# A change to a kernel

A Trainium2 kernel in raw Bass. Each change is traced through the code before it is run; then its result is given, and at the end why.

## The inputs

From the reference program:

~~~python
kernel_name = 'mk_adaln_d1_jaxref_r8_40eb1a'
~~~

The reference program's inputs, by name, type and shape:

~~~text
L0_attn_x: float32 [4, 1024, 128]
L0_attn_Wq: float32 [128, 1024]
L0_attn_bq: float32 [1024]
L0_attn_Wkv: float32 [128, 256]
L0_attn_bkv: float32 [256]
L0_attn_Wo: float32 [1024, 128]
L0_ffn_Wr: float32 [128, 32]
L0_ffn_br: float32 [32]
L0_ffn_Wg_s: float32 [128, 64]
L0_ffn_bg_s: float32 [64]
L0_ffn_Wu_s: float32 [128, 64]
L0_ffn_bu_s: float32 [64]
L0_ffn_Wd_s: float32 [64, 128]
L0_ffn_bd_s: float32 [128]
L0_ffn_Wg: float32 [32, 128, 64]
L0_ffn_bg: float32 [32, 64]
L0_ffn_Wu: float32 [32, 128, 64]
L0_ffn_bu: float32 [32, 64]
L0_ffn_Wd: float32 [32, 64, 128]
L0_ffn_bd: float32 [32, 128]
L0_c: float32 [4, 128]
L0_wmod: float32 [128, 768]
~~~

## The kernel

This version passes the check below. Parts that the changes do not touch are left out, as marked.

~~~python
import math
from contextlib import ExitStack
import numpy as np
import concourse.bass as bass
from concourse import mybir
F32 = mybir.dt.float32
F32R = mybir.dt.float32r
BF16 = mybir.dt.bfloat16
ALU = mybir.AluOpType
ACT = mybir.ActivationFunctionType
AX_X = mybir.AxisListType.X
P = 128
BATCH, TOKENS = 4, 1024
BLOCKS = TOKENS // P
HEADS = 8
HALF = 512
TILES = TOKENS // HALF
EXPERTS, INNER, TOP = 32, 64, 8
PAIRS = EXPERTS // 2
UNITS = PAIRS + 1
LN_EPS = 1e-5
MASKED = -1e30
SCALE = 1.0 / math.sqrt(P)
HI, LO = 0, 1
SHIFT_A, SCALE_A, GATE_A, SHIFT_F, SCALE_F, GATE_F = range(6)
PASSES = ((HI, HI), (LO, HI), (HI, LO))
ORDER = [3, 2, 1, 0, 7, 6, 5, 4]
PLACE = [ORDER.index(i) for i in range(BLOCKS)]
STEPS = [(0, j) for j in range(4)] + [(1, j) for j in range(8)]
NSTEP = len(STEPS)
PROB_AT = [P * i * (i + 1) // 2 for i in range(BLOCKS + 1)]
PE_A = [("project", 0), ("apply_prev", 10), ("apply_prev", 11), ("score", 7), ("turn", 0), ("score", 6), ("turn", 1),
        ("apply", 0), ("score", 5), ("turn", 2), ("apply", 1), ("score", 4), ("turn", 3), ("apply", 2)]
PE_B = [("score", 3), ("apply", 3), ("score", 2), ("turn", 4), ("turn", 5), ("project", 1), ("score", 1), ("turn", 6),
        ("apply", 4), ("score", 0), ("turn", 7), ("apply", 5), ("turn", 8), ("apply", 6), ("turn", 9),
        ("apply", 7), ("turn", 10), ("apply", 8), ("turn", 11), ("apply", 9)]
DVE_A = [("query", 0), ("out_prev", 1), ("max", 7), ("low", 0), ("max", 6), ("low", 1), ("inverse", 7), ("max", 5),
         ("inverse", 6), ("low", 2), ("max", 4), ("inverse", 5), ("low", 3), ("inverse", 4)]
DVE_B = [("max", 3), ("out", 0), ("max", 2), ("inverse", 3), ("low", 4), ("inverse", 2), ("max", 1),
         ("low", 5), ("query", 1), ("inverse", 1), ("max", 0), ("low", 6), ("inverse", 0)] + [
    ("low", s) for s in range(7, NSTEP)]
ACT_A = [("out_prev", 1), ("high", 0), ("exp", 7), ("high", 1), ("exp", 6), ("high", 2), ("exp", 5), ("high", 3),
         ("exp", 4)]
ACT_B = [("out", 0), ("exp", 3), ("high", 4), ("exp", 2), ("high", 5), ("exp", 1), ("high", 6), ("exp", 0)] + [
    ("high", s) for s in range(7, NSTEP)]
POOL_A = [("weights", 0), ("query", 0), ("norm", 7), ("norm", 6), ("norm", 5), ("norm", 4)]
POOL_B = [("norm", 3), ("norm", 2), ("query", 1), ("norm", 1), ("norm", 0)]
NEXT_HEAD = {("project", 0), ("project", 1), ("query", 0), ("query", 1), ("weights", 0)} | {
    (w, i) for w in ("score", "max", "exp", "inverse", "norm") for i in range(4)}
PE_TAIL = [("apply", 3), ("turn", 4), ("turn", 5), ("turn", 6), ("apply", 4), ("turn", 7), ("apply", 5),
           ("turn", 8), ("apply", 6), ("turn", 9), ("apply", 7), ("x", 0), ("turn", 10), ("apply", 8), ("x", 1),
           ("turn", 11), ("apply", 9), ("apply", 10), ("apply", 11), ("wo", 0), ("keys", 0), ("keys", 1),
           ("project", 0), ("values", 0), ("values", 1), ("project", 1), ("wo", 1), ("y", 0), ("score", 3),
           ("score", 2), ("wo", 2), ("score", 1), ("score", 0), ("y", 1)]
DVE_TAIL = [("stats", 0), ("out", 0), ("low", 4), ("low", 5), ("stats", 1), ("low", 6), ("aggregate", 0), ("low", 7),
            ("x", 0), ("low", 8), ("x", 1), ("low", 9), ("low", 10), ("low", 11), ("out", 1), ("k_sum", 0), ("k_sum", 1), ("query", 0),
            ("k_low", 0), ("k_low", 1), ("query", 1), ("v_low", 0), ("v_low", 1), ("y", 0), ("max", 3), ("max", 2),
            ("inverse", 3), ("inverse", 2), ("max", 1), ("max", 0), ("inverse", 1), ("inverse", 0), ("y", 1)]
ACT_TAIL = [("out", 0), ("high", 4), ("high", 5), ("high", 6), ("high", 7), ("high", 8), ("x", 0), ("high", 9),
            ("x", 1), ("high", 10), ("high", 11), ("out", 1), ("y", 0), ("k_high", 0), ("k_high", 1),
            ("v_high", 0), ("v_high", 1), ("exp", 3), ("exp", 2), ("y", 1), ("exp", 1), ("exp", 0)]
POOL_TAIL = [("rstd", 0), ("weights", 0), ("x", 0), ("x", 1), ("query", 0), ("query", 1), ("weights", 1), ("norm", 3), ("norm", 2),
             ("norm", 1), ("norm", 0)]
OLD_ROW = {"turn", "apply", "wo", "low", "high", "out"}
RING = 3
CHUNKS = [(0, 1), (1, 3), (3, 9), (9, UNITS)]
LAG = 2
def bass_adaln_attention_moe(nc, x_in, Wq, bq, Wkv, bkv, Wo, Wr, br, Wg_s, bg_s, Wu_s, bu_s, Wd_s, bd_s,
                             Wg, bg, Wu, bu, Wd, bd, c_in, wmod_in, eye_in, pe_in, mask_in, pick_in, out):
    with ExitStack() as ctx:
        def sb(name, shape, dt=F32):
            return ctx.enter_context(nc.sbuf_tensor(name, shape, dt))
        def psum(name, shape):
            return ctx.enter_context(nc.psum_tensor(name, shape, F32))
        def sem(name):
            return ctx.enter_context(nc.semaphore(name))
# ... lines 77 to 87 left out
        wo_hl = sb("wo_hl", [P, 2, HEADS, P], F32R)
# ... lines 89 to 107 left out
        yT = sb("yT", [P, 2, HALF])
# ... lines 109 to 132 left out
        oT_hl = arena[:, :].rearrange("p (a h t) -> p a h t", a=2, h=HEADS)
        w3_hl = arena[:, 0:6 * UNITS * P].rearrange("p (a m u n) -> p a m u n", a=2, m=3, u=UNITS)
        xn = yT[:, :, :].rearrange("p u (k e) -> p (u k) e", e=P)
        wo = qT[:, :].rearrange("p (h e) -> p h e", h=HEADS)
# ... lines 137 to 145 left out
        pick_raw = [wq[0:2 * EXPERTS, :, :], wo[0:2 * EXPERTS, :, :]]
        pick = qT_hl[0:2 * EXPERTS, :, :].rearrange("p a (u n) -> p (a u) n", n=P)
        turned = [psum("turned0", [P, HALF]), psum("turned1", [P, HALF])]
        mixed = psum("mixed", [P, HALF])
        project = psum("project", [P, HALF])
        scores = [psum("scores0", [P, 2 * HALF]), psum("scores1", [P, 2 * HALF])]
        y_ps = [mixed[:], scores[0][:, HALF:]]
        gate_ps = turned
        acc_ps = mixed
        misc_ps = project
        up_ps = [scores[0][:, 0:HALF], scores[0][:, HALF:]]
        weight_ps = [scores[1][:, 0:HALF], scores[1][:, HALF:]]
        mod_in = sem("mod_in")
# ... lines 159 to 186 left out
        q_sum = sem("q_sum")
# ... lines 188 to 198 left out
        o_high = sem("o_high")
        o_split = sem("o_split")
        y_mm = sem("y_mm")
        y_done = sem("y_done")
# ... lines 203 to 210 left out
        rstd2_done = sem("rstd2_done")
        xn2_done = sem("xn2_done")
# ... lines 213 to 236 left out
        CREDIT = 2
        def f32(ap):
            return ap.bitcast(F32)
        def row(b):
            return bass.ds(b, 1)
        def wait_apart(engine, loaded, count, *waits):
            known = [(signal, value if isinstance(value, int) else engine.to_reg(value)) for signal, value in waits]
            engine.wait_ge(loaded, count)
            for signal, value in known:
                engine.wait_ge(signal, value)
        def split3(pe, to, left, right, first=True, last=True):
            for n, (a, c) in enumerate(PASSES):
                mm = pe.matmul(to, left[a], right[c], start=first and n == 0, stop=last and n == 2)
            return mm
        def hl(ap, *at):
            return [ap[(slice(None), part) + at] for part in (HI, LO)]
        def is_first(t):
            return isinstance(t, int) and t == 0
# ... lines 255 to 294 left out
        ATTN_IN = 16 * 8
        FFN_IN = 16 * 15
        @block.gpsimd
        def _(pool):
# ... lines 299 to 310 left out
            def weights(n, h):
                pool.tensor_copy(wq_hl[:, HI, :], wq[:, row(h), :].rearrange("p a d -> p (a d)")).then_inc(wq_high, 1)
                wait_apart(pool, attn_in, ATTN_IN, (wq_high, n + 1))
                pool.tensor_tensor(wq_hl[:, LO, :], wq[:, row(h), :].rearrange("p a d -> p (a d)"),
                                   f32(wq_hl[:, HI, :]), ALU.subtract).then_inc(wq_split, 1)
            def query(n, u):
                at = slice(u * HALF, (u + 1) * HALF)
                wait_apart(pool, attn_in, ATTN_IN, (q_sum, CREDIT + 2 * n + u + 1))
                pool.tensor_scalar(qT_hl[:, HI, at], qT[:, at], 1.0, 1.0, ALU.mult, ALU.mult).then_inc(q_high, 1)
                pool.wait_ge(q_high, 2 * n + u + 1)
                pool.tensor_tensor(qT_hl[:, LO, at], qT[:, at], f32(qT_hl[:, HI, at]), ALU.subtract).then_inc(q_split, 1)
            def norm(n, i):
                wait_apart(pool, attn_in, ATTN_IN, (inverted, BLOCKS * n + PLACE[i] + 1))
                at = slice(PROB_AT[i], PROB_AT[i + 1])
                pool.tensor_scalar(probs[:, at], probs[:, at], rtotal[:, i:i + 1], 1.0, ALU.mult, ALU.mult)\
                    .then_inc(normed, 1)
            def segment(todo, n, h, more):
                for what, i in todo:
                    if (what, i) in NEXT_HEAD:
                        if more:
                            {"weights": lambda n, i: weights(n, h + 1), "norm": norm, "query": query}[what](n + 1, i)
                    else:
                        norm(n, i)
            def rstd_of(b):
                wait_apart(pool, attn_in, ATTN_IN, (ln_step, b * 3 + 3))
                pool.tensor_tensor(rstd[:], var_eps[:], minus_half[:], ALU.pow).then_inc(rstd_done, 1)
            def split_x(b, u):
                at = slice(u * HALF, (u + 1) * HALF)
                wait_apart(pool, attn_in, ATTN_IN, (hT_done, b * 2 + u + 1))
                pool.tensor_scalar(hT_hl[:, HI, at], hT[:, at], 1.0, 1.0, ALU.mult, ALU.mult).then_inc(hT_high, 1)
                pool.wait_ge(hT_high, b * 2 + u + 1)
                pool.tensor_tensor(hT_hl[:, LO, at], hT[:, at], f32(hT_hl[:, HI, at]), ALU.subtract)\
                    .then_inc(hT_split, 1)
            def prepare(b):
                for what, i in POOL_TAIL:
                    if what == "rstd":
                        rstd_of(b)
                    elif what == "x":
                        split_x(b, i)
                    elif what == "weights":
                        weights(b * HEADS + i, i)
                    else:
                        {"norm": norm, "query": query}[what](b * HEADS, i)
            def heads(b):
                first = b * HEADS
                segment(POOL_A[1:], first, 0, True)
                with pool.Fori(0, HEADS - 2) as h:
                    segment(POOL_B, first + h, h, True)
                    segment(POOL_A, first + (h + 1), h + 1, True)
                segment(POOL_B, first + (HEADS - 2), HEADS - 2, True)
                segment(POOL_A, first + (HEADS - 1), HEADS - 1, False)
# ... lines 362 to 370 left out
            def rstd2(t):
                wait_apart(pool, ffn_in, FFN_IN, (ln2_step, t * 3 + 3))
                pool.tensor_tensor(rstd[:, 0:4], var_eps[:, 0:4], minus_half[:, 0:4], ALU.pow).then_inc(rstd2_done, 1)
            def split_x2(t, r):
                wait_apart(pool, ffn_in, FFN_IN, (x2_done, t + 1))
                pool.tensor_scalar(x2T_hl[:, HI, r, :], x2T[:, r, :], 1.0, 1.0, ALU.mult, ALU.mult).then_inc(x2_high, 1)
                pool.wait_ge(x2_high, t + 1)
                pool.tensor_tensor(x2T_hl[:, LO, r, :], x2T[:, r, :], f32(x2T_hl[:, HI, r, :]), ALU.subtract)\
                    .then_inc(x2_split, 1)
            def split_hidden(g, r):
                wait_apart(pool, ffn_in, FFN_IN, (down_mm, CREDIT + g - 1), (hidden, g + 1))
                pool.tensor_scalar(act_hl[:, HI, r, :], hf[:, r, :], 1.0, 1.0, ALU.mult, ALU.mult).then_inc(act_high, 1)
                pool.wait_ge(act_high, g + 1)
                pool.tensor_tensor(act_hl[:, LO, r, :], hf[:, r, :], f32(act_hl[:, HI, r, :]), ALU.subtract)\
                    .then_inc(act_split, 1)
            def tile_body(b, u, more):
                t = b * TILES + u
                for p in range(UNITS):
                    split_hidden(t * UNITS + p, (u + p) % 2)
                    if more and p == 4:
                        rstd2(t + 1)
                    if more and p == 7:
                        split_x2(t + 1, (u + 1) % 2)
            rstd2(0)
            split_x2(0, 0)
            with pool.Fori(0, BATCH - 1) as b:
                tile_body(b, 0, True)
                tile_body(b, 1, True)
# ... lines 399 to 401 left out
        def _(dve):
# ... lines 403 to 416 left out
            dve.tensor_copy(mod[:].rearrange("p b j -> p j b"),
                            project[:, 0:6 * BATCH].rearrange("p (j b) -> p j b", j=6)).then_inc(dve_setup, 1)
            dve.wait_ge(dve_setup, 4)
            gates = list(enumerate((GATE_A, GATE_F)))
            for k, j in gates:
                last = dve.tensor_scalar(sign[:, k, :], mod[:, :, j], 0.0, 2.0, ALU.is_ge, ALU.mult)
            last.then_inc(dve_setup, 1)
            dve.wait_ge(dve_setup, 5)
            for k, j in gates:
                last = dve.scalar_tensor_tensor(floor[:, k, :], sign[:, k, :], -1.0, mod[:, :, j], ALU.add, ALU.mult)
            last.then_inc(dve_setup, 1)
            dve.wait_ge(dve_setup, 6)
            dve.tensor_scalar(floor[:], floor[:], 0.25, None, ALU.max).then_inc(dve_setup, 1)
# ... lines 430 to 432 left out
            for j in (SCALE_A, SCALE_F):
                last = dve.tensor_scalar(mod[:, :, j], mod[:, :, j], 1.0, None, ALU.add)
            last.then_inc(dve_setup, 1)
            dve.wait_ge(dve_setup, 8)
            def query(n, u):
                at = slice(u * HALF, (u + 1) * HALF)
                dve.wait_ge(q_split, CREDIT + 2 * n + u - 1)
                dve.wait_ge(q_mm, 2 * n + u + 1)
                return at
            def query_of(n, h, u):
                at = query(n, u)
                dve.scalar_tensor_tensor(qT[:, at], project[:], bqT[:, row(h)], peT[:, at], ALU.add, ALU.add)\
                    .then_inc(q_sum, 1)
            def maximum(n, i):
                k = PLACE[i]
                dve.wait_ge(score_mm, BLOCKS * n + k + 1)
                dve.tensor_reduce(nmax[:, i:i + 1], scores[k % 2][:, 0:P * (i + 1)], AX_X, ALU.max, negate=True)\
                    .then_inc(max_done, 1)
            def inverse(n, i):
                dve.wait_ge(exp_done, BLOCKS * n + PLACE[i] + 1)
                dve.reciprocal(rtotal[:, i:i + 1], total[:, i:i + 1]).then_inc(inverted, 1)
            def low(n, s):
                u, j = STEPS[s]
                at = slice(P * max(j - 4 * u, 0), HALF)
                dve.wait_ge(p_high, NSTEP * n + s + 1)
                dve.tensor_tensor(pT_hl[:, LO, s % RING, at], turned[s % 2][:, at], f32(pT_hl[:, HI, s % RING, at]),
                                  ALU.subtract).then_inc(p_split, 1)
            def out_low(n, h, u):
                at = slice(u * HALF, (u + 1) * HALF)
                dve.wait_ge(o_high, 2 * n + u + 1)
                dve.scalar_tensor_tensor(oT_hl[:, LO, row(h), at].rearrange("p a t -> p (a t)"), mixed[:], bkvT[:, 1:2],
                                         f32(oT_hl[:, HI, row(h), at].rearrange("p a t -> p (a t)")),
                                         ALU.add, ALU.subtract).then_inc(o_split, 1)
# ... lines 466 to 482 left out
            def statistics(b, u):
                if u == 0:
                    dve.tensor_copy(ln_mod[:], mod[:, row(b), SHIFT_A:SCALE_A + 1].rearrange("p a j -> p (a j)"))
                for k in range(4 * u, 4 * u + 4):
                    last = dve.bn_stats(stats[:, k, :], x[:, row(b * BLOCKS + k), :].rearrange("p a e -> p (a e)"))
                if u == 1:
                    last.then_inc(ln_step, 1)
            def aggregate(b):
                wait_apart(dve, x_first, 16, (ln_step, b * 3 + 1))
                for k in range(BLOCKS):
                    last = dve.bn_aggr(mv[:, k, :], stats[:, k, :])
                last.then_inc(ln_step, 1)
                dve.wait_ge(ln_step, b * 3 + 2)
                dve.tensor_scalar(var_eps[:], mv[:, :, 1], LN_EPS, None, ALU.add).then_inc(ln_step, 1)
            def normalise(b, u):
                if u == 0:
                    dve.wait_ge(rstd_done, b + 1)
                for k in range(4 * u, 4 * u + 4):
                    last = dve.tensor_scalar(xn[:, k, :], x[:, row(b * BLOCKS + k), :].rearrange("p a e -> p (a e)"),
                                             mv[:, k, 0:1], rstd[:, k:k + 1], ALU.subtract, ALU.mult)
                last.then_inc(xn_done, 1)
            def key_sum(b, u):
                at = slice(u * HALF, (u + 1) * HALF)
                dve.wait_ge(k_mm, b * 2 + u + 1)
                dve.scalar_tensor_tensor(kT[:, at], scores[0][:, at], bkvT[:, 0:1], peT[:, at], ALU.add, ALU.add)\
                    .then_inc(k_sum, 1)
            def key_low(b, u):
                at = slice(u * HALF, (u + 1) * HALF)
                dve.wait_ge(k_high, b * 2 + u + 1)
                dve.scalar_tensor_tensor(kT_hl[:, LO, at], kT[:, at], SCALE, f32(kT_hl[:, HI, at]),
                                         ALU.mult, ALU.subtract).then_inc(k_split, 1)
            def value_low(b, u):
                at = slice(u * HALF, (u + 1) * HALF)
                dve.wait_ge(v_high, b * 2 + u + 1)
                dve.tensor_tensor(v_hl[:, LO, at], turned[u][:], f32(v_hl[:, HI, at]), ALU.subtract)\
                    .then_inc(v_split, 1)
            def add_attention(b, u):
                dve.wait_ge(y_turned, b * 2 + u + 1)
                rows = x[:, bass.ds(b * BLOCKS + 4 * u, 4), :]
                dve.tensor_tensor(rows, y_ps[u].rearrange("p (k e) -> p k e", k=4), rows, ALU.add)\
                    .then_inc(x1_done, 1)
            def turn_row(b, old, new):
                n = (b + 1) * HEADS - 1
                if old:
                    dve.tensor_copy(cur[:, GATE_A:GATE_A + 1], mod[:, row(b), GATE_A:GATE_A + 1].rearrange("p a j -> p (a j)"))
                for what, i in DVE_TAIL:
                    if not (old if what in OLD_ROW or what == "y" else new):
                        continue
                    if what == "stats":
                        statistics(b + 1, i)
                    elif what == "aggregate":
                        aggregate(b + 1)
                    elif what == "query":
                        query_of(n + 1, 0, i)
                    elif what == "out":
                        out_low(n, HEADS - 1, i)
                    elif what in ("max", "inverse"):
                        {"max": maximum, "inverse": inverse}[what](n + 1, i)
                    elif what == "low":
                        low(n, i)
                    elif what == "y":
                        add_attention(b, i)
                    else:
                        {"x": normalise, "k_sum": key_sum, "k_low": key_low, "v_low": value_low}[what](b + 1, i)
            def heads(b):
                first = b * HEADS
                segment(DVE_A, first, 0, True, False)
                with dve.Fori(0, HEADS - 2) as h:
                    segment(DVE_B, first + h, h, True, True)
                    segment(DVE_A, first + (h + 1), h + 1, True, True)
                segment(DVE_B, first + (HEADS - 2), HEADS - 2, True, True)
                segment(DVE_A, first + (HEADS - 1), HEADS - 1, False, True)
# ... lines 555 to 562 left out
            def stats2(t, b):
                dve.wait_ge(x1_done, CREDIT + 2 * BATCH)
                dve.tensor_copy(ln_mod[:], mod[:, row(b), SHIFT_F:SCALE_F + 1].rearrange("p a j -> p (a j)"))
                for k in range(4):
                    last = dve.bn_stats(stats[:, k, :], x[:, row(t * 4 + k), :].rearrange("p a e -> p (a e)"))
                last.then_inc(ln2_step, 1)
                wait_apart(dve, ffn_in, FFN_IN, (ln2_step, t * 3 + 1))
                for k in range(4):
                    last = dve.bn_aggr(mv[:, k, :], stats[:, k, :])
                last.then_inc(ln2_step, 1)
                dve.wait_ge(ln2_step, t * 3 + 2)
                dve.tensor_scalar(var_eps[:, 0:4], mv[:, 0:4, 1], LN_EPS, None, ALU.add).then_inc(ln2_step, 1)
            def normalise2(t):
                dve.wait_ge(rstd2_done, t + 1)
                for k in range(4):
                    last = dve.tensor_scalar(xn[:, k, :], x[:, row(t * 4 + k), :].rearrange("p a e -> p (a e)"),
                                             mv[:, k, 0:1], rstd[:, k:k + 1], ALU.subtract, ALU.mult)
                last.then_inc(xn2_done, 1)
            def add_br(t):
                dve.wait_ge(logit_mm, t + 1)
                for k in range(4):
                    last = dve.tensor_tensor(lg[:, k, :], misc_ps[:, k * EXPERTS:(k + 1) * EXPERTS], br_rows[:], ALU.add)
                last.then_inc(logit_done, 1)
            def route(t):
                wait_apart(dve, ffn_in, FFN_IN, (aff_done, t + 1))
                for k in range(4):
                    last = dve.max(top[:, k, :], aff[:, k, :])
                last.then_inc(route_step, 1)
                wait_apart(dve, ffn_in, FFN_IN, (route_step, t * 4 + 1))
                for k in range(4):
                    dve.match_replace(rest[:, k, :], top[:, k, :], aff[:, k, :], 0.0)
                dve.tensor_reduce(top_sum[:], top[:], AX_X, ALU.add).then_inc(route_step, 1)
                dve.wait_ge(route_step, t * 4 + 2)
                dve.tensor_tensor(chosen[:], aff[:], rest[:], ALU.subtract)
                dve.tensor_scalar(top_eps[:], top_sum[:], 1e-9, None, ALU.add).then_inc(route_step, 1)
                dve.wait_ge(route_step, t * 4 + 3)
                dve.reciprocal(top_inv[:], top_eps[:]).then_inc(route_step, 1)
                dve.wait_ge(route_step, t * 4 + 4)
                for k in range(4):
                    for c in range(2):
                        last = dve.tensor_scalar(weight2[:, k, c * EXPERTS:(c + 1) * EXPERTS], chosen[:, k, :],
                                                 top_inv[:, k:k + 1], None, ALU.mult)
                last.then_inc(weight_done, 1)
            def split_weight(t, r):
                dve.wait_ge(weight_turned, t + 1)
                dve.tensor_copy(weightT[:, r, :], misc_ps[0:2 * EXPERTS, :]).then_inc(weight_high, 1)
                dve.wait_ge(weight_high, t + 1)
                dve.tensor_tensor(weightT[EXPERTS:, r, :], misc_ps[EXPERTS:2 * EXPERTS, :],
                                  f32(weightT[EXPERTS:, r, :]), ALU.subtract).then_inc(weight_split, 1)
            def hidden_of(t, p, r):
                g = t * UNITS + p
                dve.wait_ge(silu_done, g + 1)
                dve.wait_ge(up_mm, g + 1)
                if p == PAIRS:
                    dve.wait_ge(act_split, CREDIT + g - 1)
                    dve.scalar_tensor_tensor(hf[:, r, :], up_ps[r], b2[:, 1, p:p + 1], gs[:, r, :], ALU.add, ALU.mult)\
                        .then_inc(hidden, 1)
                    return
                dve.scalar_tensor_tensor(prod[:, r, :], up_ps[r], b2[:, 1, p:p + 1], gs[:, r, :], ALU.add, ALU.mult)\
                    .then_inc(prod_done, 1)
                dve.wait_ge(act_split, CREDIT + g - 1)
                dve.wait_ge(prod_done, t * PAIRS + p + 1)
                dve.tensor_tensor(hf[:, r, :], prod[:, r, :], weight_ps[r], ALU.mult).then_inc(hidden, 1)
            def gate_of(b):
                dve.wait_ge(y2_done, b * TILES + 1)
                dve.tensor_copy(cur[:, GATE_F:], mod[:, row(b), GATE_F:].rearrange("p a j -> p (a j)"))
                dve.tensor_tensor(gate_bds[:], mod[:, row(b), GATE_F:].rearrange("p a j -> p (a j)"), bds[:], ALU.mult)\
                    .then_inc(gate_cur, 1)
            def add_out(t):
                dve.wait_ge(y2_turned, t + 1)
                rows = x[:, bass.ds(t * 4, 4), :]
                dve.tensor_tensor(rows, misc_ps[:].rearrange("p (k e) -> p k e", k=4), rows, ALU.add)\
                    .then_inc(out_done, 1)
            def tile_body(b, u, more):
                t = b * TILES + u
                r1 = (u + 1) % 2
                for p in range(LAG + 1, UNITS):
                    hidden_of(t, p, (u + p) % 2)
                    if p == 3 and u == 0:
                        gate_of(b)
                    if more:
                        if p == 3:
                            stats2(t + 1, b + u)
                        if p == 5:
                            normalise2(t + 1)
                        if p == 9:
                            add_br(t + 1)
                        if p == 11:
                            route(t + 1)
                        if p == 13:
                            split_weight(t + 1, r1)
                if more:
                    for p in range(LAG + 1):
                        hidden_of(t + 1, p, (r1 + p) % 2)
                add_out(t)
            dve.wait_ge(ffn_in, FFN_IN)
            dve.memset(f32(bd_l[:]), 0.0)
            dve.tensor_copy(bd_h[:], bd2[:]).then_inc(bd_high, 1)
            dve.wait_ge(bd_high, 1)
            dve.tensor_tensor(bd_l[0:EXPERTS, :], bd2[0:EXPERTS, :], f32(bd_h[0:EXPERTS, :]), ALU.subtract)\
                .then_inc(bd_split, 1)
            stats2(0, 0)
            normalise2(0)
            n = 0
            for a, c in CHUNKS:
                for m in range(3):
                    n += 1
                    dve.wait_ge(w_high, n)
                    dve.tensor_tensor(w3_hl[:, LO, m, a:c, :], w3[:, m, a:c, :], f32(w3_hl[:, HI, m, a:c, :]),
                                      ALU.subtract).then_inc(w_split, 1)
                if a == 0:
                    add_br(0)
                    route(0)
                    split_weight(0, 0)
            for p in range(LAG + 1):
                hidden_of(0, p, p % 2)
            with dve.Fori(0, BATCH - 1) as b:
                tile_body(b, 0, True)
                tile_body(b, 1, True)
# ... lines 682 to 684 left out
        def _(act):
# ... lines 686 to 688 left out
            def exponent(n, i):
                k = PLACE[i]
                act.wait_ge(max_done, BLOCKS * n + k + 1)
                act.activation(probs[:, PROB_AT[i]:PROB_AT[i + 1]], scores[k % 2][:, 0:P * (i + 1)], ACT.Exp,
                               bias=nmax[:, i:i + 1], accum_out=total[:, i:i + 1]).then_inc(exp_done, 1)
            def high(n, s):
                u, j = STEPS[s]
                at = slice(P * max(j - 4 * u, 0), HALF)
                act.wait_ge(applied, NSTEP * n + s + 1)
                act.wait_ge(p_turned, NSTEP * n + s + 1)
                act.activation(pT_hl[:, HI, s % RING, at], turned[s % 2][:, at], ACT.Copy).then_inc(p_high, 1)
            def out_high(n, h, u):
                at = slice(u * HALF, (u + 1) * HALF)
                wait_apart(act, attn_in, ATTN_IN, (applied, RING + NSTEP * n + (4, 12)[u]))
                act.activation(oT_hl[:, HI, row(h), at].rearrange("p a t -> p (a t)"), mixed[:], ACT.Identity,
                               bias=bkvT[:, 1:2]).then_inc(o_high, 1)
            def segment(todo, n, h, more, prev):
                for what, i in todo:
                    if what == "exp":
# ... lines 708 to 717 left out
            def modulate(b, u):
                at = slice(u * HALF, (u + 1) * HALF)
                act.wait_ge(x_turned, b * 2 + u + 1)
                act.activation(hT[:, at], scores[0][:, at], ACT.Identity, bias=ln_mod[:, 0:1],
                               scale=ln_mod[:, 1:2]).then_inc(hT_done, 1)
            def key_high(b, u):
                at = slice(u * HALF, (u + 1) * HALF)
                act.wait_ge(k_sum, b * 2 + u + 1)
                act.activation(kT_hl[:, HI, at], kT[:, at], ACT.Copy, scale=SCALE).then_inc(k_high, 1)
            def value_high(b, u):
                at = slice(u * HALF, (u + 1) * HALF)
                act.wait_ge(v_mm, b * 2 + u + 1)
                act.activation(v_hl[:, HI, at], turned[u][:], ACT.Copy).then_inc(v_high, 1)
            def gated(b, u):
                act.wait_ge(y_mm, b * 2 + u + 1)
                act.activation(yT[:, u, :], scores[1][:, u * HALF:(u + 1) * HALF], ACT.Identity,
                               scale=cur[:, GATE_A:GATE_A + 1]).then_inc(y_done, 1)
            def turn_row(b, old, new):
                n = (b + 1) * HEADS - 1
                for what, i in ACT_TAIL:
                    if not (old if what in OLD_ROW or what == "y" else new):
                        continue
                    if what == "exp":
                        exponent(n + 1, i)
                    elif what == "out":
                        out_high(n, HEADS - 1, i)
                    elif what == "high":
                        high(n, i)
                    elif what == "y":
                        gated(b, i)
                    else:
                        {"x": modulate, "k_high": key_high, "v_high": value_high}[what](b + 1, i)
            def heads(b):
                first = b * HEADS
                segment(ACT_A, first, 0, True, False)
                with act.Fori(0, HEADS - 2) as h:
                    segment(ACT_B, first + h, h, True, True)
                    segment(ACT_A, first + (h + 1), h + 1, True, True)
                segment(ACT_B, first + (HEADS - 2), HEADS - 2, True, True)
                segment(ACT_A, first + (HEADS - 1), HEADS - 1, False, True)
# ... lines 758 to 765 left out
            def modulate2(t, r):
                act.wait_ge(x2_turned, t + 1)
                act.activation(x2T[:, r, :], misc_ps[:], ACT.Identity, bias=ln_mod[:, 0:1], scale=ln_mod[:, 1:2])\
                    .then_inc(x2_done, 1)
            def affinity(t):
                act.wait_ge(logit_done, t + 1)
                act.activation(aff[:], lg[:], ACT.Sigmoid).then_inc(aff_done, 1)
            def silu(t, p, r):
                g = t * UNITS + p
                if p >= 2 or not is_first(t):
                    act.wait_ge(hidden, g - 1)
                act.wait_ge(gate_mm, g + 1)
                act.activation(gs[:, r, :], gate_ps[r][:], ACT.Silu, bias=b2[:, 0, p:p + 1]).then_inc(silu_done, 1)
            def gated_out(t, b):
                act.wait_ge(gate_cur, b + 1)
                act.wait_ge(down_mm, CREDIT + (t + 1) * UNITS)
                act.activation(yT[:, 1, :], acc_ps[:], ACT.Identity, bias=gate_bds[:], scale=cur[:, GATE_F:])\
                    .then_inc(y2_done, 1)
            def tile_body(b, u, more):
                t = b * TILES + u
                r1 = (u + 1) % 2
                for p in range(LAG + 1, UNITS):
                    silu(t, p, (u + p) % 2)
                    if more and p == 6:
                        modulate2(t + 1, r1)
                    if more and p == 10:
                        affinity(t + 1)
                if more:
                    for p in range(2):
                        silu(t + 1, p, (r1 + p) % 2)
                gated_out(t, b)
                if more:
# ... lines 798 to 812 left out
        def _(pe):
# ... lines 814 to 817 left out
            for j in range(6):
                mm = pe.matmul(project[:, j * BATCH:(j + 1) * BATCH], wmod[:, j * P:(j + 1) * P], cT[:, 3, :],
                               start=True, stop=True)
            mm.then_inc(mod_mm, 1)
            pe.wait_ge(attn_in, ATTN_IN)
            pe.wait_ge(pool_setup, 5)
            def project_q(n, u):
                at = slice(u * HALF, (u + 1) * HALF)
                pe.wait_ge(wq_split, n + 1)
                pe.wait_ge(q_sum, CREDIT + 2 * n + u)
                split3(pe, project[:], hl(wq_hl), hl(hT_hl, at)).then_inc(q_mm, 1)
            def score(n, i, wait=True):
                k, u = PLACE[i], i // 4
                pe.wait_ge(q_split, CREDIT + 2 * n + u + 1)
                if wait:
                    pe.wait_ge(exp_done, BLOCKS * n + k - 1)
                width = P * (i + 1)
                diagonal = slice(P * i, width)
                for c in range(0, width, HALF):
                    at = slice(c, min(c + HALF, width))
                    q, kk = hl(qT_hl, slice(P * i, P * (i + 1))), hl(kT_hl, at)
                    pe.matmul(scores[k % 2][:, at], q[HI], kk[HI], start=True, stop=False)
                    if at.stop == width:
                        pe.matmul(scores[k % 2][:, diagonal], eye_b[:], mask_b[:], start=False, stop=False)
                    pe.matmul(scores[k % 2][:, at], q[HI], kk[LO], start=False, stop=False)
                    mm = pe.matmul(scores[k % 2][:, at], q[LO], kk[HI], start=False, stop=True)
                mm.then_inc(score_mm, 1)
            def turn(n, s):
                u, j = STEPS[s]
                pe.wait_ge(normed, BLOCKS * n + 4 * (u + 1))
                pe.wait_ge(p_split, CREDIT + NSTEP * n + s - 1)
                for i in range(max(j, 4 * u), 4 * (u + 1)):
                    mm = pe.transpose(turned[s % 2][:, P * (i - 4 * u):P * (i - 4 * u + 1)],
                                      probs[:, PROB_AT[i] + P * j:PROB_AT[i] + P * (j + 1)], eye[:])
                mm.then_inc(p_turned, 1)
            def apply(n, s):
                u, j = STEPS[s]
                at = slice(P * max(j - 4 * u, 0), HALF)
                pe.wait_ge(p_split, CREDIT + NSTEP * n + s + 1)
                if j == 0:
                    pe.wait_ge(o_split, CREDIT + 2 * n + u)
                values = hl(v_hl, slice(P * j, P * (j + 1)))
                split3(pe, mixed[:, at], values, [pT_hl[:, a, s % RING, at] for a in (HI, LO)],
                       first=(j == 0), last=(j == 4 * u + 3)).then_inc(applied, 1)
            def segment(todo, n, more, prev):
                for what, i in todo:
                    if what == "apply_prev":
                        if prev:
                            apply(n - 1, i)
                        continue
                    m = n + 1 if (what, i) in NEXT_HEAD else n
                    if (what, i) in NEXT_HEAD and not more:
                        continue
                    {"score": score, "turn": turn, "apply": apply, "project": project_q}[what](m, i)
            def turn_x(b, u):
                pe.wait_ge(xn_done, b * 2 + u + 1)
                for k in range(4 * u, 4 * u + 4):
                    mm = pe.transpose(scores[0][:, P * k:P * (k + 1)], xn[:, k, :], eye[:])
                mm.then_inc(x_turned, 1)
            def keys(b, u):
                at = slice(u * HALF, (u + 1) * HALF)
                pe.wait_ge(hT_split, b * 2 + u + 1)
                split3(pe, scores[0][:, at], hl(wkv_hl, slice(0, P)), hl(hT_hl, at)).then_inc(k_mm, 1)
            def values(b, u):
                for k in range(4 * u, 4 * u + 4):
                    mm = split3(pe, turned[u][:, P * (k - 4 * u):P * (k - 4 * u + 1)],
                                hl(hT_hl, slice(P * k, P * (k + 1))), hl(wkv_hl, slice(P, 2 * P)))
                mm.then_inc(v_mm, 1)
            def project_out(b, part):
                u = min(part, 1)
                if part < 2:
                    pe.wait_ge(o_split, CREDIT + b * 2 * HEADS + 2 * HEADS - 1 + u)
                at = slice(u * HALF, (u + 1) * HALF)
                for h in (range(HEADS), range(HEADS // 2), range(HEADS // 2, HEADS))[part]:
                    mm = split3(pe, scores[1][:, at], hl(wo_hl, h), hl(oT_hl, h, at),
                                first=(h == 0), last=(h == HEADS - 1))
                if part != 1:
                    mm.then_inc(y_mm, 1)
            def turn_y(b, u):
                pe.wait_ge(y_done, b * 2 + u + 1)
                for k in range(4):
                    mm = pe.transpose(y_ps[u][:, P * k:P * (k + 1)], yT[:, u, P * k:P * (k + 1)], eye[:])
                mm.then_inc(y_turned, 1)
            def turn_row(b, old, new):
                n = (b + 1) * HEADS - 1
                for what, i in PE_TAIL:
                    if not (old if what in OLD_ROW or what == "y" else new):
                        continue
                    if what in ("turn", "apply"):
                        {"turn": turn, "apply": apply}[what](n, i)
                    elif what in ("wo", "y"):
                        {"wo": project_out, "y": turn_y}[what](b, i)
                    elif what == "project":
                        project_q(n + 1, i)
                    elif what == "score":
                        if i == 3:
                            pe.wait_ge(k_split, b * 2 + 4)
                        if i == 2 and old:
                            pe.wait_ge(y_done, b * 2 + 1)
                        score(n + 1, i, wait=PLACE[i] >= 2)
                    else:
                        {"x": turn_x, "keys": keys, "values": values}[what](b + 1, i)
            def heads(b):
                first = b * HEADS
                pe.wait_ge(v_split, 2 * b + 2)
                segment(PE_A[:1], first, True, False)
                pe.wait_ge(x1_done, CREDIT + 2 * b)
                segment(PE_A[1:], first, True, False)
                with pe.Fori(0, HEADS - 2) as h:
                    segment(PE_B, first + h, True, True)
                    segment(PE_A, first + (h + 1), True, True)
                segment(PE_B, first + (HEADS - 2), True, True)
                segment(PE_A, first + (HEADS - 1), False, True)
# ... lines 931 to 936 left out
            def turn_x2(t):
                pe.wait_ge(xn2_done, t + 1)
                for k in range(4):
                    mm = pe.transpose(misc_ps[:, P * k:P * (k + 1)], xn[:, k, :], eye[:])
                mm.then_inc(x2_turned, 1)
            def logits(t, r):
                pe.wait_ge(x2_done, t + 1)
                for k in range(4):
                    mm = pe.matmul(misc_ps[:, EXPERTS * k:EXPERTS * (k + 1)], x2T[:, r, P * k:P * (k + 1)], wr[:],
                                   start=True, stop=True)
                mm.then_inc(logit_mm, 1)
            def turn_weights(t):
                wait_apart(pe, pool_setup, 5, (weight_done, t + 1))
                for k in range(4):
                    mm = pe.transpose(misc_ps[0:2 * EXPERTS, P * k:P * (k + 1)], weight2[:, k, :], eye[:])
                mm.then_inc(weight_turned, 1)
            def up_gate(t, g, p, q, r):
                if p == 0:
                    pe.wait_ge(x2_split, t + 1)
                    pe.wait_ge(weight_split, t + 1)
                pe.wait_ge(silu_done, g - 1) if p >= 2 or not is_first(t) else None
                right = [x2T_hl[:, a, q, :] for a in (HI, LO)]
                split3(pe, gate_ps[r][:], hl(w3_hl, 0, p), right).then_inc(gate_mm, 1)
                if p >= 2 or not is_first(t):
                    pe.wait_ge(hidden, g - 1)
                if p < PAIRS:
                    pe.matmul(weight_ps[r], pick[:, p, :], weightT[:, q, :], start=True, stop=True)
                split3(pe, up_ps[r], hl(w3_hl, 1, p), right).then_inc(up_mm, 1)
            def down(t, g, p, q, r):
                if p == 0:
                    pe.wait_ge(y2_done, t + 1)
                    pe.matmul(acc_ps[:], bd_h[:], weightT[:, q, :], start=True, stop=False)
                    pe.matmul(acc_ps[:], bd_l[:], weightT[:, q, :], start=False, stop=False)
                pe.wait_ge(act_split, CREDIT + g + 1)
                mm = split3(pe, acc_ps[:], hl(w3_hl, 2, p), [act_hl[:, a, r, :] for a in (HI, LO)],
                            first=False, last=(p == PAIRS)).then_inc(down_mm, 1)
                return mm
            def turn_out(t):
                pe.wait_ge(y2_done, t + 2)
                for k in range(4):
                    mm = pe.transpose(misc_ps[:, P * k:P * (k + 1)], yT[:, 1, P * k:P * (k + 1)], eye[:])
                mm.then_inc(y2_turned, 1)
            def tile_body(b, u, more):
                t = b * TILES + u
                q, q1 = u % 2, (u + 1) % 2
                for p in range(LAG + 1, UNITS):
                    up_gate(t, t * UNITS + p, p, q, (u + p) % 2)
                    down(t, t * UNITS + p - LAG, p - LAG, q, (u + p) % 2)
                    if more:
                        if p == 6:
                            turn_x2(t + 1)
                        if p == 8:
                            logits(t + 1, q1)
                        if p == 12:
                            turn_weights(t + 1)
                for p in range(LAG):
                    if more:
                        up_gate(t + 1, (t + 1) * UNITS + p, p, q1, (q1 + p) % 2)
                    down(t, t * UNITS + UNITS - LAG + p, UNITS - LAG + p, q, (u + UNITS - LAG + p) % 2)
                if more:
# ... lines 997 to 1017 left out
_INS = ['L0_attn_x', 'L0_attn_Wq', 'L0_attn_bq', 'L0_attn_Wkv', 'L0_attn_bkv', 'L0_attn_Wo', 'L0_ffn_Wr',
        'L0_ffn_br', 'L0_ffn_Wg_s', 'L0_ffn_bg_s', 'L0_ffn_Wu_s', 'L0_ffn_bu_s', 'L0_ffn_Wd_s', 'L0_ffn_bd_s',
        'L0_ffn_Wg', 'L0_ffn_bg', 'L0_ffn_Wu', 'L0_ffn_bu', 'L0_ffn_Wd', 'L0_ffn_bd', 'L0_c', 'L0_wmod']
_OUTS = [((BATCH, TOKENS, P), 'float32')]
# ... lines 1022 to 1049 left out
def kernel(**inputs):
# ... lines 1051 to 1056 left out
    for name, a in [(name, laid_out(name, _np.asarray(inputs[name]))) for name in _INS] + list(constants().items()):
        a = _np.ascontiguousarray(a)
        arrays[f"in_{name}_dram"] = a
        args.append(nc.dram_tensor(f"in_{name}_dram", a.shape, _mybir.dt.from_np(a.dtype), kind="ExternalInput").ap())
    for i, (shape, dtype) in enumerate(_OUTS):
        dt = _mybir.dt.from_np(_np.dtype(dtype))
        args.append(nc.dram_tensor(f"out_{i}_dram", shape, dt, kind="ExternalOutput").ap())
# ... lines 1064 to 1068 left out
~~~

## The check

Each version is built for the chip and then run in the instruction-level simulator with its race detector on. The run must end, and the outputs must be finite and agree with the reference within bounds. A version can fail by a data race, a semaphore race, a deadlock, NaN or inf, wrong values, a read of memory that it has not written, or a refusal by the build. The simulator fills memory that was never written with NaN and refuses most reads of bytes that still belong to an earlier tile. The race detector takes semaphore waits and drains, with what follows from them, as order. Queue order serves between TensorE's matmuls and transposes, except in the row-tile case below; on another engine it does not order a compute instruction's write after an earlier compute instruction's read, whatever the distance. It also counts as data races, when nothing orders them, two engines on one PSUM bank and 32-partition quadrant, reads included; two matmuls from different row tiles of one tiling mode into one bank and quadrant; and two Pool instructions in which different Q7 cores both read or both write the same 16 partitions, the cores being counted from each operand's start partition. A wait on an engine's compute instruction covers its earlier compute instructions. Most reads of SBUF or PSUM bytes last written under another tensor's name are refused, padding included.

## Change 1, to the kernel above

~~~diff
--- before.py
+++ after.py
@@ -47,11 +47,11 @@
 POOL_B = [("norm", 3), ("norm", 2), ("query", 1), ("norm", 1), ("norm", 0)]
 NEXT_HEAD = {("project", 0), ("project", 1), ("query", 0), ("query", 1), ("weights", 0)} | {
     (w, i) for w in ("score", "max", "exp", "inverse", "norm") for i in range(4)}
-PE_TAIL = [("apply", 3), ("turn", 4), ("turn", 5), ("turn", 6), ("apply", 4), ("turn", 7), ("apply", 5),
+PE_TAIL = [("apply", 3), ("wo", 0), ("turn", 4), ("turn", 5), ("wo", 1), ("turn", 6), ("apply", 4), ("turn", 7), ("apply", 5),
            ("turn", 8), ("apply", 6), ("turn", 9), ("apply", 7), ("x", 0), ("turn", 10), ("apply", 8), ("x", 1),
-           ("turn", 11), ("apply", 9), ("apply", 10), ("apply", 11), ("wo", 0), ("keys", 0), ("keys", 1),
-           ("project", 0), ("values", 0), ("values", 1), ("project", 1), ("wo", 1), ("y", 0), ("score", 3),
-           ("score", 2), ("wo", 2), ("score", 1), ("score", 0), ("y", 1)]
+           ("turn", 11), ("apply", 9), ("apply", 10), ("apply", 11), ("wo", 2), ("wo", 3), ("keys", 0),
+           ("keys", 1), ("project", 0), ("values", 0), ("values", 1), ("project", 1), ("wo", 4), ("wo", 5), ("y", 0),
+           ("score", 3), ("score", 2), ("wo", 6), ("wo", 7), ("score", 1), ("score", 0), ("y", 1)]
 DVE_TAIL = [("stats", 0), ("out", 0), ("low", 4), ("low", 5), ("stats", 1), ("low", 6), ("aggregate", 0), ("low", 7),
             ("x", 0), ("low", 8), ("x", 1), ("low", 9), ("low", 10), ("low", 11), ("out", 1), ("k_sum", 0), ("k_sum", 1), ("query", 0),
             ("k_low", 0), ("k_low", 1), ("query", 1), ("v_low", 0), ("v_low", 1), ("y", 0), ("max", 3), ("max", 2),
@@ -149,6 +149,7 @@
         mixed = psum("mixed", [P, HALF])
         project = psum("project", [P, HALF])
         scores = [psum("scores0", [P, 2 * HALF]), psum("scores1", [P, 2 * HALF])]
+        wo_ps = [project[:], scores[1][:, HALF:]]
         y_ps = [mixed[:], scores[0][:, HALF:]]
         gate_ps = turned
         acc_ps = mixed
@@ -730,7 +731,7 @@
                 act.activation(v_hl[:, HI, at], turned[u][:], ACT.Copy).then_inc(v_high, 1)
             def gated(b, u):
                 act.wait_ge(y_mm, b * 2 + u + 1)
-                act.activation(yT[:, u, :], scores[1][:, u * HALF:(u + 1) * HALF], ACT.Identity,
+                act.activation(yT[:, u, :], wo_ps[u], ACT.Identity,
                                scale=cur[:, GATE_A:GATE_A + 1]).then_inc(y_done, 1)
             def turn_row(b, old, new):
                 n = (b + 1) * HEADS - 1
@@ -884,14 +885,17 @@
                                 hl(hT_hl, slice(P * k, P * (k + 1))), hl(wkv_hl, slice(P, 2 * P)))
                 mm.then_inc(v_mm, 1)
             def project_out(b, part):
-                u = min(part, 1)
-                if part < 2:
-                    pe.wait_ge(o_split, CREDIT + b * 2 * HEADS + 2 * HEADS - 1 + u)
-                at = slice(u * HALF, (u + 1) * HALF)
-                for h in (range(HEADS), range(HEADS // 2), range(HEADS // 2, HEADS))[part]:
-                    mm = split3(pe, scores[1][:, at], hl(wo_hl, h), hl(oT_hl, h, at),
-                                first=(h == 0), last=(h == HEADS - 1))
-                if part != 1:
+                u, h = part // 4, part % 4 * 2
+                at = slice(u * HALF, (u + 1) * HALF)
+                if part == 0:
+                    pe.wait_ge(q_sum, CREDIT + b * 2 * HEADS + 2 * HEADS)
+                if part == 3:
+                    pe.wait_ge(o_split, CREDIT + b * 2 * HEADS + 2 * HEADS - 1)
+                if part == 7:
+                    pe.wait_ge(o_split, CREDIT + b * 2 * HEADS + 2 * HEADS)
+                for k in (h, h + 1):
+                    mm = split3(pe, wo_ps[u], hl(wo_hl, k), hl(oT_hl, k, at), first=(k == 0), last=(k == HEADS - 1))
+                if h + 2 == HEADS:
                     mm.then_inc(y_mm, 1)
             def turn_y(b, u):
                 pe.wait_ge(y_done, b * 2 + u + 1)
@@ -908,12 +912,12 @@
                     elif what in ("wo", "y"):
                         {"wo": project_out, "y": turn_y}[what](b, i)
                     elif what == "project":
+                        if i == 0 and old:
+                            pe.wait_ge(y_done, b * 2 + 1)
                         project_q(n + 1, i)
                     elif what == "score":
                         if i == 3:
                             pe.wait_ge(k_split, b * 2 + 4)
-                        if i == 2 and old:
-                            pe.wait_ge(y_done, b * 2 + 1)
                         score(n + 1, i, wait=PLACE[i] >= 2)
                     else:
                         {"x": turn_x, "keys": keys, "values": values}[what](b + 1, i)
~~~

### Trace

1. The diff, hunk by hunk.
   - `PE_TAIL`: `wo` goes from three parts to eight. Parts 0 and 1 follow `apply 3` and `turn 5`, parts 2 and 3 follow `apply 11`, parts 4 and 5 precede `("y", 0)`, and parts 6 and 7 follow `score 2`.
   - `wo_ps = [project[:], scores[1][:, HALF:]]`: token half 0 accumulates in bank `project` instead of the low bank of `scores1`.
   - `gated`: reads `wo_ps[u]`.
   - `project_out`: two heads per part. It waits on `q_sum` at part 0 and on `o_split` at parts 3 and 7, and increments `y_mm` at parts 3 and 7.
   - `turn_row` of PE: the `y_done` wait moves from `score 2` to `project 0`.

2. `project` bank, new writer at part 0. Could DVE still be reading the last q projection? `query_of(n, h, u)` increments `q_sum` once per half, so after the row's last head, n = 8b+7, the count is CREDIT + 16b + 16. Part 0 waits for `CREDIT + b * 2 * HEADS + 2 * HEADS`, the same number: CREDIT+16 for b=0, CREDIT+32 for b=1, CREDIT+64 for b=3. Those queries belong to `DVE_B` of the preceding segment and need nothing from this tail, so the wait is ordered and can be met.

3. Accumulation in `project`. The group opens with `first=(k == 0)` at part 0 and closes at part 3. Between them PE issues turns (banks `turned`), applies (`mixed`) and `turn_x` (`scores[0]`). None has `start` in the `project` bank, so no has_written bits are cleared there. Half 1 accumulates in the high bank of `scores1` over parts 4 to 7. Scores 3 and 2 come between. Score 3 has k=0 and writes `scores[0]`. Score 2 has k=1 and width 384, all in the low bank of `scores1`. The Trainium skill's PSUM page says a first matmul clears bits over its own 2 KiB bank only, so the partial sum survives.

4. Operands of the early parts. Parts 0 and 1 read `oT_hl` heads 0 to 3, half 0. For n = 8b+7, `apply(n, 0)` already waited for `o_split` at CREDIT + 2n, which covers both halves of heads 0 to 6. Part 2 (heads 4, 5) is covered too. Part 3 reads heads 6 and 7 and waits CREDIT + 16b + 15 = CREDIT + 2n + 1, the increment of `out_low(n, 7, 0)`. Parts 4 to 6 read half 1 of heads 0 to 5, also covered. Part 7 waits CREDIT + 16b + 16, half 1 of head 7. The HI parts follow because `out_low` waits for `o_high`. The writers of `wo_hl` are in left-out lines; its first read is only somewhat earlier than before.

5. `y_mm` and `yT`. Part 3 (h=6) and part 7 increment, giving 2b+1 and 2b+2, as `gated` expects. `gated(b, 0)` overwrites `yT[:, 0, :]`, which is also `xn[:, 0:4, :]`. Its wait is met by part 3, after both `turn_x` calls on PE, so their reads of `xn` are covered.

6. Next user of `project`: does `project_q(n + 1, 0)` overwrite it while ACT reads? It now waits `y_done` at 2b+1, incremented by `gated(b, 0)`. ACT reaches that after `("out", 1)`, which needs only `apply 11`; part 3 is issued before `project 0`. No cycle arises.

7. The removed wait before score 2. It guarded the low bank of `scores1` against ACT's read of y half 0. That data now lies in `project`, so the guard has no job there. The high bank read by `gated(b, 1)` is next written by score 6 of the new row, behind `pe.wait_ge(x1_done, CREDIT + 2 * b)` for the new b. Part 4's own write to the high bank follows turns that waited `normed` at 8n+8, hence every `exp` of head n, including i=4 with width 640. These close.

8. Waits that left with the old part 1. Old `("wo", 1)` waited `o_split` at CREDIT + 16b + 16 and stood before `("y", 0)`. The new wait with that value is at part 7, after `("y", 0)`. Does anything else protect bank `mixed`? `turn_y(b, 0)` transposes into `y_ps[0]`, which is `mixed[:]`. The previous readers of `mixed` are ACT `out_high(n, 7, 1)` and DVE `out_low(n, 7, 1)`, the latter with `mixed[:]` as its input.

9. Rows with a successor, for example b=0 with old and new true. Before `("y", 0)` PE passes `("project", 1)`, which waits `q_sum` at CREDIT + 2(n+1) + 1. The increment is by `query_of(n+1, 0, 0)`. `DVE_TAIL` has `("out", 1), ("k_sum", 0), ("k_sum", 1), ("query", 0)`, so the wait also covers the earlier `out_low`. In these rows `mixed` is protected.

10. Last row, b=3, n=31, `new` false. The two flags, `BATCH` = 4 and the filter `old if what in OLD_ROW or what == "y" else new` show this case; its call is in left-out lines, but row 3 has no next row to interleave. PE skips keys, project, values, x and scores. Its list becomes `apply 11, wo 2, wo 3, wo 4, wo 5, y 0, wo 6, wo 7, y 1`. The waits after `apply 11` and before the transposes of `turn_y(3, 0)` are:
   - part 3: `o_split` at CREDIT + 63, met by `out_low(31, 7, 0)`, the half before;
   - parts 4 and 5: none;
   - `turn_y`: `y_done` at 7.

11. Does `y_done` = 7 imply the DVE read? `gated(3, 0)` waits `y_mm` at 7, from part 3, which carries only CREDIT + 63. On ACT it follows `out_high(31, 7, 1)`, so ACT's read of `mixed` is covered. DVE's `out_low(31, 7, 1)` starts on `o_high` = 64, the increment of that same `out_high`, and increments `o_split` to CREDIT + 64. Nobody waits for that value until part 7, after the transposes. The `cur` copy that `gated` uses is DVE's first instruction in the tail, before `out_low`, so it orders nothing here either.

12. Consequence. DVE's 512-column read of `mixed` and PE's four transposes into `mixed` both follow `out_high(31, 7, 1)` with no edge between them. They share bank and all quadrants. The Trainium skill's PSUM page names a TensorE write against a VectorE read of one bank and quadrant as a collision that the hardware does not arbitrate. Typical timing may put the read first, as `gated` and parts 4 and 5 take time, but the detector counts waits and not durations.

13. Weighing. Heads, counts, accumulation groups and the new bank for half 0 all hold, no wait lacks its increment, and the operand kinds are unchanged. The one open place is `mixed` in the final row, where the next-row instructions that hide the lost `o_split` wait are absent. The forecast is a data race between `out_low(31, 7, 1)` and `turn_y(3, 0)`; what remains in doubt is only the left-out call of the last row.

Verdict before the run: it fails with a data race (chance of passing: 8 in 100).

### Result

The version failed with a data race.

~~~text
PsumBankConflict: PSUM bank conflict (core 0): PE WRITE(mixed) and the earlier DVE READ(mixed) both use PSUM bank 2, partitions 0-31, and nothing orders them: the earlier instruction is DVE instruction #1178 and engine PE is only synchronized with DVE instructions through #1177.
Prior Instruction I-2113 : DVE TensorScalarPtr wait:S[o_high]>=64 out=[dt.float32r@arena_set+15872:[[16384, 128], [1, 512]]] in=[dt.float32@mixed_set:[[512, 128], [1, 512]], dt.float32@bkvT_set+1:[[2, 128], [1, 1]], dt.float32@arena_set+7680:[[16384, 128], [1, 512]]] op0=AluOpType.add reverse0=False op1=AluOpType.subtract reverse1=False apply_transpose=False is_tensor_scalar_addr=False is_scalar_tensor_tensor=True is_tensor_tensor_scan=False negate_second_output=False  update:S[o_split]++1
Current Instruction I-5713 :  PE Matmult wait:S[y_done]>=7 out=[dt.float32@mixed_set:[[512, 128], [1, 128]]] in=[dt.float32@eye_set:[[128, 128], [1, 128]], dt.float32@yT_set:[[1024, 128], [1, 128]]] start_tensor_calc=True stop_tensor_calc=True is_transpose=True tile_size=(128, 128) tile_position=(0, 0) 
~~~

## Trying a fix

Steps 8 to 12 found this fault: DVE #1178, waiting `o_high` >= 64, is `out_low(31, 7, 1)` reading `mixed`. The PE transpose waiting `y_done` >= 7 is `turn_y(3, 0)`. PE needs `o_split` at CREDIT + 64 before it, not at part 7, where the change put it.

~~~diff
--- before.py
+++ after.py
@@ -892,6 +892,4 @@
                 if part == 3:
                     pe.wait_ge(o_split, CREDIT + b * 2 * HEADS + 2 * HEADS - 1)
-                if part == 7:
-                    pe.wait_ge(o_split, CREDIT + b * 2 * HEADS + 2 * HEADS)
                 for k in (h, h + 1):
                     mm = split3(pe, wo_ps[u], hl(wo_hl, k), hl(oT_hl, k, at), first=(k == 0), last=(k == HEADS - 1))
@@ -899,4 +897,6 @@
                     mm.then_inc(y_mm, 1)
             def turn_y(b, u):
+                if u == 0:
+                    pe.wait_ge(o_split, CREDIT + b * 2 * HEADS + 2 * HEADS)
                 pe.wait_ge(y_done, b * 2 + u + 1)
                 for k in range(4):
~~~

The wait now stands before the first transpose into `mixed`, so the last row follows `out_low(31, 7, 1)`. Part 7 comes after `("y", 0)` in every row and stays covered. The increment needs only `apply 11` and `out_high`, both free of `turn_y`, so no cycle arises; the next row's increments follow from later PE work. The remaining risk is a second fault hidden behind this one, perhaps in left-out lines or among the banks that moved. Chance of passing: 88 in 100.

The patched version passed the check.

The run confirms the order between `out_low(31, 7, 1)` and the transposes into `mixed`; the patched version was not run on a chip. The patch cures the fault, and the parts of `wo` stay where the change put them. It gives up the overlap of those transposes with DVE's read. A wait at `if part == 4:` would order them too, but would also hold back parts 4 and 5, which write another bank.

## Why change 1 failed

The deciding rule stands in the check: TensorE and VectorE must not use one bank and quadrant when nothing orders them; the Trainium skill's PSUM page bars their using it at the same time. The page says the hardware does not arbitrate, so a chip would be harmed whenever the two overlap. Parts 4 and 5 run between, and whether they ever overlap there is not run. Before the change, the wait in old part 1 stood ahead of `("y", 0)` in every row.

The trace in hindsight. The forecast was right. Steps 8 to 12 decided it, with step 11 showing that `y_done` at 7 carries no order for the DVE read; 63, 64 and 7 recount correctly.

Step 2 is partly false: "Those queries belong to `DVE_B` of the preceding segment". Only `("query", 1)` stands in `DVE_B`; `("query", 0)` stands in `DVE_A`. Both precede the tail, so its conclusion stands.

Step 10 rested on the left-out call of the last row; the message settles it, since 7 and 64 are that row's values. Step 4 left the writers of `wo_hl` unseen; the patched version keeps those early reads and passed.

To carry over. When a semaphore wait moves later in an engine's program or leaves it, look at every access, read or write, that now comes before it and that it also guarded, and repeat the search for the last row, where the next row's instructions and their waits drop out.
